# A change to a kernel

A Trainium2 kernel in raw Bass. Each change is traced through the code before it is run; then its result is given, and at the end why.

## The kernel

This version passes the check below. Parts that the changes do not touch are left out, as marked.

~~~python
from contextlib import ExitStack
import concourse.bass as bass
from concourse import mybir
P = 128
BANK = 512
ALU = mybir.AluOpType
ACT = mybir.ActivationFunctionType
AX = mybir.AxisListType
F32 = mybir.dt.float32
F16 = mybir.dt.float16
BF16 = mybir.dt.bfloat16
I32 = mybir.dt.int32
# ... lines 13 to 18 left out
H_SCALE = 8.0
ADJ_SCALE = 256.0
SUP_SCALE = 64.0
class Tile:
    def __init__(self, half, odd):
        self.half, self.odd = half, odd
        self.n = half * 2 + odd
        self.fixed = isinstance(half, int)
    def __add__(self, k):
        return Tile(self.half + (self.odd + k) // 2, (self.odd + k) % 2)
    def within(self, a, b):
        return not self.fixed or a <= self.n < b
def fixed(n):
    return Tile(n // 2, n % 2)
def over_tiles(eng, step, first, loop, tail, end):
    for n in range(first, loop):
        step(fixed(n))
    if tail > loop:
        with eng.Fori(loop // 2, tail // 2) as i:
            step(Tile(i, 0))
            step(Tile(i, 1))
    for n in range(tail, end):
        step(fixed(n))
def wait(eng, sem, count):
    if not isinstance(count, int) or count > 0:
        eng.wait_ge(sem, count)
# ... lines 45 to 55 stand in the diff
    LAST = N - (T - 1) * P
    assert D == BANK and T % 2 == 0 and T >= 12 and 96 < LAST < P
    with ExitStack() as ctx:
        def sb(name, shape, dt):
            return ctx.enter_context(nc.sbuf_tensor(name, shape, dt))
        NP = T * P
        mem = {
            "x1": sb("x1", [P, T, D], F32),
            "sup": sb("sup", [P, T * D], F32),
            "work": sb("work", [P, 4 * NP], F32),
            "ident": sb("ident", [P, P], F32),
# ... lines 67 to 97 stand in the diff
        def sem(name):
            return ctx.enter_context(nc.semaphore(name))
        x1, ident, ones, bias = mem["x1"], mem["ident"], mem["ones"], mem["bias"]
        rstd, nmr, rows_out, h, flag = mem["rstd"], mem["nmr"], mem["rows_out"], mem["h"], mem["flag"]
        sup = [mem["sup"][:, k * T * D // 2:(k + 1) * T * D // 2].bitcast(F16)
               .rearrange("p (t d) -> p t d", d=D) for k in range(2)]
        sup_hi, sup_lo = sup
        work = mem["work"]
        adj_raw = [work[:, k * NP:(k + 1) * NP] for k in range(2)]
# ... lines 107 to 114 stand in the diff
        hT_lo = mem["hT"][:, 2 * D:4 * D].rearrange("p (k d) -> p k d", k=2)
        bn6 = sb("bn6", [P, 2, 6], F32)
        mv = sb("mv", [P, 2, 2], F32)
        ve = sb("ve", [P, 2], F32)
# ... lines 119 to 129 stand in the diff
        w_in = sem("w_in")
        bias_in = sem("bias_in")
        padded = sem("padded")
        blank = sem("blank")
        ident_done = sem("ident_done")
        ones_done = sem("ones_done")
        w_hi_done = sem("w_hi_done")
        w_lo_done = sem("w_lo_done")
        linked = sem("linked")
# ... lines 139 to 141 left out
        h_done = sem("h_done")
        hT_done = sem("hT_done")
        hhi_done = sem("hhi_done")
        hlo_done = sem("hlo_done")
        sup_done = sem("sup_done")
# ... lines 147 to 155 stand in the diff
        h2_done = sem("h2_done")
        rows_done = sem("rows_done")
        row_ones = sem("row_ones")
# ... lines 159 to 171 stand in the diff
            load_x(fixed(0))
            load_x(fixed(1))
            sp.dma_start(w_raw, w0.rearrange("(c p) n -> p c n", p=P)).then_inc(w_in, 16)
# ... lines 175 to 198 stand in the diff
        @block.gpsimd
        def _(pool):
            nc.gpsimd.memset(ident[:], 0.0).then_inc(blank, 1)
            pool.wait_ge(blank, 1)
            nc.gpsimd.affine_select(out=ident[:], in_=ident[:], compare_op=ALU.not_equal, fill=1.0, base=0,
                                    pattern=[[-1, P]], channel_multiplier=1).then_inc(ident_done, 1)
            pool.wait_ge(bias_in, 16)
            def add_bias(t):
                pool.wait_ge(h_done, t.n + 1)
                nc.gpsimd.tensor_tensor(x1[:, t.n, :], x1[:, t.n, :], bias[:], ALU.add).then_inc(bias_added, 1)
            def add_rows(t):
# ... lines 210 to 215 stand in the diff
        def _(act):
            def root(n, count):
                act.wait_ge(var_done, count)
                nc.scalar.activation(sd[:, 0:n], ve[:, 0:n], ACT.Sqrt).then_inc(root_done, 1)
            def normalize(t):
                act.wait_ge(stat_done, t.half + 1)
                wait(act, hT_done, t.n - 1)
                nc.scalar.activation(h[:, t.odd, :], x1[:, t.n, :], ACT.Relu, bias=nmr[:, bass.ds(t.n, 1)],
                                     scale=rstd[:, bass.ds(t.n, 1)]).then_inc(h_done, 1)
# ... lines 225 to 256 stand in the diff
                nc.scalar.activation(rows_out[:, t.odd, :], x1[:, t.n, :], ACT.Relu,
# ... lines 258 to 271 stand in the diff
        def _(dve):
            def link(ins, count):
                ins.then_inc(linked, 1)
                dve.wait_ge(linked, count)
            def hold():
                nc.vector.memset(held[:], 0.0)
            def statistics(first, n, base):
                hold()
                for k in range(n):
                    ins = nc.vector.bn_stats(bn6[:, k, :], x1[:, first.n + k, :])
                link(ins, base + 1)
                hold()
                for k in range(n):
                    ins = nc.vector.bn_aggr(mv[:, k, :], bn6[:, k, :])
                link(ins, base + 2)
                nc.vector.tensor_scalar(ve[:, 0:n], mv[:, 0:n, 1], EPS, None, ALU.add).then_inc(var_done, 1)
            def scales(first, n, base, count):
                dve.wait_ge(root_done, count)
                link(nc.vector.reciprocal(r0[:, 0:n], sd[:, 0:n]), base + 3)
                link(nc.vector.tensor_tensor(r1[:, 0:n], r0[:, 0:n], r0[:, 0:n], ALU.mult), base + 4)
                link(nc.vector.tensor_tensor(r1[:, 0:n], r1[:, 0:n], ve[:, 0:n], ALU.mult), base + 5)
                link(nc.vector.tensor_scalar(r1[:, 0:n], r1[:, 0:n], -0.5, 1.5, ALU.mult, ALU.add), base + 6)
                link(nc.vector.tensor_tensor(rstd[:, bass.ds(first.n, n)], r0[:, 0:n], r1[:, 0:n], ALU.mult),
                     base + 7)
                nc.vector.scalar_tensor_tensor(out=nmr[:, bass.ds(first.n, n)], in0=mv[:, 0:n, 0], scalar=-1.0,
                                               in1=rstd[:, bass.ds(first.n, n)], op0=ALU.mult,
                                               op1=ALU.mult).then_inc(stat_done, 1)
            LINKS = 7
            nc.vector.memset(x1[96:P, T - 1, :], 0.0)
            for k in range(2):
                ins = nc.vector.memset(adj_raw[k][:, N:NP], 0.0)
            ins.then_inc(padded, 1)
# ... lines 304 to 374 stand in the diff
        @block.tensor
        def _(pe):
            def transpose_h(t):
                pe.wait_ge(h_done, t.n + 1)
                wait(pe, hlo_done, t.n - 1)
                for c in range(C):
                    mm = nc.tensor.transpose(ps_hT[t.odd][:, c * P:(c + 1) * P], h[:, t.odd, c * P:(c + 1) * P],
                                             ident[:])
                mm.then_inc(hT_done, 1)
            def times_w(t):
                pe.wait_ge(hlo_done, t.n + 1)
# ... lines 386 to 417 stand in the diff
                if s.within(-1, T - 1):
                    transpose_h(s + 1)
                if s.fixed and s.n == 0:
# ... lines 421 to 442 stand in the diff
    NP = T * P
    LAST = N - (T - 1) * P
    DK = D // HEADS
    E = pairs.shape[0]
    EROWS = max(r for r in range(1, P + 1) if E % r == 0)
    ECOLS = E // EROWS
    COLS = [(c, min(BANK, NP - c)) for c in range(0, NP, BANK)]
    assert N * N < 1 << 24
    assert DK == 64
    with ExitStack() as ctx:
        def sb(name, shape, dt):
            return ctx.enter_context(nc.sbuf_tensor(name, shape, dt))
        def sem(name):
            return ctx.enter_context(nc.semaphore(name))
        x1, ident, ones = mem["x1"], mem["ident"], mem["ones"]
        rstd, nmr = mem["rstd"], mem["nmr"]
# ... lines 459 to 465 stand in the diff
        x1_tile = mem["h"][:, 1, :]
        h2T = mem["hT"][:, 0:2 * D].bitcast(F32)
        qT = mem["hT"][:, 2 * D:4 * D].bitcast(F32)
        wide = [x1[:].rearrange("p t d -> p (t d)")[:, k * NP:(k + 1) * NP] for k in range(4)]
        bias_of, scale_of, score, factor = wide
        off_diag = mem["bias"][:, 0:P]
        diag = mem["bias"][:, P:2 * P]
        meanT = mem["bias"][:, 2 * P:3 * P]
        bqT = sb("bqT", [P, C], F32)
        bkT = sb("bkT", [P, C], F32)
        pair_ids = sb("pair_ids", [EROWS, ECOLS, 2], I32)
        places = sb("places", [EROWS, ECOLS], U32)
        place = sb("place", [EROWS, 1], U32)
        held = sb("held_scatter", [P, 1], F32)
        top = sb("top", [P, 1], F32)
        minus_top = sb("minus_top", [P, 1], F32)
        total = sb("total", [P, 1], F32)
        share = sb("share", [P, 1], F32)
# ... lines 484 to 490 stand in the diff
        wT_done = sem("wT_done")
        wT_kept = sem("wT_kept")
        h2_made = sem("h2_made")
        h2_kept = sem("h2_kept")
        h2T_done = sem("h2T_done")
        h2T_kept = sem("h2T_kept")
# ... lines 497 to 508 left out
        qh_kept = sem("qh_kept")
# ... lines 510 to 515 left out
        exp_done = sem("exp_done")
        factor_done = sem("factor_done")
        meanT_done = sem("meanT_done")
        meanT_kept = sem("meanT_kept")
        mean_used = sem("mean_used")
# ... lines 521 to 526 stand in the diff
        def _(sp):
            sp.dma_start(pair_ids[:], pairs.rearrange("(p c) k -> p c k", p=EROWS)).then_inc(small_in, 16)
            for k in range(C):
                sp.dma_start(bqT[:, k:k + 1], bq.rearrange("(c p a) -> c p a", p=P, a=1)[k]).then_inc(small_in, 16)
                sp.dma_start(bkT[:, k:k + 1], bk.rearrange("(c p a) -> c p a", p=P, a=1)[k]).then_inc(small_in, 16)
            sp.dma_start(x1_dram[0:(T - 1) * P, :].rearrange("(t p) d -> p t d", p=P),
                         x1[:, 0:T - 1, :]).then_inc(x1_saved, 16)
            sp.dma_start(x1_dram[(T - 1) * P:N, :], x1[0:LAST, T - 1, :]).then_inc(x1_saved, 16)
            for n in range(2 * C):
                w = wk if n < C else wq
                wait(sp, wT_done, n)
                sp.dma_start(w_rows, w[(n % C) * P:(n % C + 1) * P, :]).then_inc(w_rows_in, 16)
            sp.wait_ge(wide_clear, 1)
            with sp.Fori(0, T - 1) as t:
                sp.dma_start(listed_rows[bass.ds(t * P, P), :], score[:, 0:N]).then_inc(zeros_stored, 16)
            sp.dma_start(listed_rows[(T - 1) * P:N, :], score[0:LAST, 0:N]).then_inc(zeros_stored, 16)
            sp.wait_ge(zeros_stored, 16 * T)
            sp.wait_ge(scattered, 16 * ECOLS)
            def tile(t, rows):
                wait(sp, result_done, t)
                for a, b in row_parts(rows):
                    at = bass.ds(t * P + a, b - a)
                    sp.dma_start(bias_of[a:b, 0:N], adj[at, :]).then_inc(tile_in, 16)
                    sp.dma_start(scale_of[a:b, 0:N], listed_rows[at, :]).then_inc(tile_in, 16)
                    sp.dma_start(x1_tile[a:b, :], x1_dram[at, :]).then_inc(tile_in, 16)
                sp.wait_ge(result_done, t + 1)
                for a, b in row_parts(rows):
                    sp.dma_start(out[bass.ds(t * P + a, b - a), :], result[a:b, :]).then_inc(result_stored, 16)
# ... lines 555 to 558 left out
            sp.wait_ge(result_stored, 16 * (T - 1 + len(row_parts(LAST))))
        @block.gpsimd
        def _(pool):
# ... lines 562 to 564 left out
            for block_, fill in ((off_diag, 0.0), (diag, SELF_SCORE)):
                ins = nc.gpsimd.affine_select(out=block_, in_=block_, compare_op=ALU.not_equal, fill=fill, base=0,
                                              pattern=[[-1, P]], channel_multiplier=1)
            ins.then_inc(diag_done, 1)
            pool.wait_ge(places_done, 1)
            pool.wait_ge(zeros_stored, 16 * T)
            def scatter(j):
                wait(pool, scattered, j * 16)
                nc.gpsimd.tensor_copy(place[:], places[:, bass.ds(j, 1)]).then_inc(place_done, 1)
                pool.wait_ge(place_done, j + 1)
                nc.gpsimd.tensor_tensor(held[:], ones[:], ones[:], ALU.mult)
                nc.gpsimd.indirect_dma_start(out=listed_dram, in_=ones[0:EROWS, :], in_offset=None,
                                             out_offset=bass.IndirectOffsetOnAxis(ap=place[:], axis=0)
# ... lines 578 to 583 left out
        def _(act):
            def make_h2(t):
                wait(act, h2T_done, t)
                wait(act, h2_kept, t)
                nc.scalar.activation(h2_tile, x1[:, t, :], ACT.Relu, bias=nmr[:, bass.ds(t, 1)],
                                     scale=rstd[:, bass.ds(t, 1)]).then_inc(h2_made, 1)
                act.wait_ge(h2_made, t + 1)
                nc.scalar.activation(h2[:, t, :], h2_tile, ACT.Copy).then_inc(h2_kept, 1)
# ... lines 592 to 594 left out
            def tile(t):
                act.wait_ge(qh_done, t)
                nc.scalar.activation(h2_tile, h2[:, t, :], ACT.Copy).then_inc(q_tile, 1)
                for head in range(HEADS):
                    act.wait_ge(top_done, t * HEADS + head + 1)
# ... lines 600 to 605 stand in the diff
        def _(dve):
            for n in range(2 * C):
# ... lines 608 to 621 stand in the diff
                                                  bkT[:, c:c + 1], None, ALU.add)
                ins.then_inc(k_kept, 1)
            keep_k(0)
            with dve.Fori(1, T) as t:
                keep_k(t)
            dve.wait_ge(x1_saved, 32)
            dve.wait_ge(h2_kept, T)
            nc.vector.memset(x1[:], 0.0).then_inc(wide_clear, 1)
# ... lines 630 to 632 left out
            def tile(t, loads):
                made = [0]
                def link(ins):
                    made[0] += 1
                    ins.then_inc(chain, 1)
# ... lines 638 to 644 stand in the diff
                    ins = nc.vector.tensor_scalar(qT[:, c * P:(c + 1) * P], ps_P[:, c * P:(c + 1) * P],
                                                  bqT[:, c:c + 1], None, ALU.add)
                ins.then_inc(q_kept, 1)
                dve.wait_ge(tile_in, loads)
                link(nc.vector.tensor_scalar(bias_of, bias_of, 1.0, None, ALU.is_equal))
                link(nc.vector.scalar_tensor_tensor(out=scale_of, in0=scale_of, scalar=float(DK) ** -0.5,
                                                    in1=bias_of, op0=ALU.mult, op1=ALU.mult))
                link(nc.vector.tensor_scalar(bias_of, bias_of, -1.0, MASKED, ALU.add, ALU.mult))
                here = bass.ds(t * P, P)
                nc.vector.tensor_tensor(scale_of[:, here], scale_of[:, here], off_diag, ALU.mult)
                link(nc.vector.tensor_tensor(bias_of[:, here], bias_of[:, here], off_diag, ALU.mult))
                link(nc.vector.tensor_tensor(bias_of[:, here], bias_of[:, here], diag, ALU.add))
# ... lines 657 to 663 stand in the diff
                    link(nc.vector.tensor_tensor(score, score, bias_of, ALU.add))
                    link(nc.vector.tensor_reduce(top[:], score, AX.X, ALU.max))
                    nc.vector.tensor_scalar(minus_top[:], top[:], -1.0, None, ALU.mult).then_inc(top_done, 1)
                    dve.wait_ge(exp_done, t * HEADS + head + 1)
                    link(nc.vector.reciprocal(share[:], total[:]))
                    link(nc.vector.tensor_scalar(share[:], share[:], 1.0 / HEADS, None, ALU.mult))
                    if head == 0:
                        ins = nc.vector.tensor_scalar(factor, score, share[:], None, ALU.mult)
                    else:
                        ins = nc.vector.scalar_tensor_tensor(out=factor, in0=score, scalar=share[:], in1=factor,
                                                             op0=ALU.mult, op1=ALU.add)
                    ins.then_inc(factor_done, 1)
                    dve.wait_ge(factor_done, t * HEADS + head + 1)
                for j in range(T):
                    dve.wait_ge(meanT_done, t * T + j + 1)
                    wait(dve, mean_used, t * T + j)
# ... lines 680 to 686 stand in the diff
            tile(T - 1, 16 * LOADS * (T - 1 + len(row_parts(LAST))))
        @block.tensor
        def _(pe):
            for n in range(2 * C):
                pe.wait_ge(w_rows_in, 16 * (n + 1))
                wait(pe, wT_kept, n)
                for c in range(C):
                    mm = nc.tensor.transpose(ps_T[:, c * P:(c + 1) * P], w_rows[:, c * P:(c + 1) * P], ident[:])
                mm.then_inc(wT_done, 1)
            pe.wait_ge(wT_kept, 2 * C)
            def transpose_h2(done):
                for c in range(C):
                    mm = nc.tensor.transpose(ps_T[:, c * P:(c + 1) * P], h2_tile[:, c * P:(c + 1) * P], ident[:])
                mm.then_inc(done, 1)
            def project(wT, done):
                for c in range(C):
                    for k in range(C):
                        mm = nc.tensor.matmul(ps_P[:, c * P:(c + 1) * P], wT[:, k, c * P:(c + 1) * P],
                                              h2T[:, k * P:(k + 1) * P], start=(k == 0), stop=(k == C - 1))
                mm.then_inc(done, 1)
            def keys(t):
                pe.wait_ge(h2_made, t + 1)
                wait(pe, h2T_kept, t)
                transpose_h2(h2T_done)
                pe.wait_ge(h2T_kept, t + 1)
                wait(pe, k_kept, t)
# ... lines 713 to 717 left out
            pe.wait_ge(h2_kept, T)
            def tile(t):
                pe.wait_ge(q_tile, t + 1)
                wait(pe, qh_kept, t)
                transpose_h2(qh_done)
                pe.wait_ge(qh_kept, t + 1)
                wait(pe, q_kept, t)
                project(wqT, q_done)
                pe.wait_ge(q_kept, t + 1)
                for head in range(HEADS):
# ... lines 728 to 734 stand in the diff
                    wait(pe, meanT_kept, t * T + j)
                    nc.tensor.transpose(ps_M[:, 0:P], factor[:, j * P:(j + 1) * P], ident[:]).then_inc(meanT_done, 1)
# ... lines 737 to 743 stand in the diff
                tile(t)
_INS = ['x', 'adj', 'L0_gnn_weight', 'L0_gnn_bias', 'L1_gnn_rel_pair_index', 'L1_gnn_Wq', 'L1_gnn_bq',
        'L1_gnn_Wk', 'L1_gnn_bk']
def kernel(**inputs):
    import numpy as _np
# ... lines 749 to 753 left out
    for name in _INS:
        a = _np.ascontiguousarray(inputs[name])
        arrays[f"in_{name}_dram"] = a
        args.append(nc.dram_tensor(f"in_{name}_dram", a.shape, _mybir.dt.from_np(a.dtype), kind="ExternalInput").ap())
    args.append(nc.dram_tensor("out_0_dram", inputs['x'].shape, _mybir.dt.float32, kind="ExternalOutput").ap())
# ... lines 759 to 761 left out
~~~

## The check

Each version is built for the chip and then run in the instruction-level simulator with its race detector on. The run must end, and the outputs must be finite and agree with the reference within bounds. A version can fail by a data race, a semaphore race, a deadlock, NaN or inf, wrong values, a read of memory that it has not written, or a refusal by the build. The simulator fills memory that was never written with NaN and refuses most reads of bytes that still belong to an earlier tile.

## Change 1, to the kernel above

~~~diff
--- before.py
+++ after.py
@@ -45,11 +45,6 @@
 def row_parts(rows):
     full = rows - rows % 16
     return [(a, b) for a, b in ((0, full), (full, rows)) if b > a]
-def groups_of(blocks):
-    n = -(-blocks // 4)
-    n += n % 2
-    sizes = [blocks // n + (k < blocks % n) for k in range(n)]
-    return [(sum(sizes[:k]), sizes[k]) for k in range(n)]
 def gnn_kernel(nc, x, adj, w0, b0, pairs, wq, bq, wk, bk, out):
     N, D = x.shape
     T = -(-N // P)
@@ -67,31 +62,28 @@
             "ones": sb("ones", [P, 1], F32),
             "rstd": sb("rstd", [P, T], F32),
             "nmr": sb("nmr", [P, T], F32),
-            "weights": sb("weights", [P, 8 * D], F32),
+            "halves": sb("halves", [P, NP], F32),
+            "weights": sb("weights", [P, 4 * D], F32),
             "rows_out": sb("rows_out", [P, 2, D], F32),
             "h": sb("h", [P, 2, D], F32),
             "hT": sb("hT", [P, 4 * D], F16),
             "bias": sb("bias", [P, D], F32),
             "flag": sb("flag", [1, 1], I32),
         }
-        banks = [ctx.enter_context(nc.psum_tensor(f"bank{k}", [P, BANK], F32)) for k in range(8)]
-        layer0_and_diagonal(nc, mem, banks, x, adj, w0, b0, out)
+        psum = ctx.enter_context(nc.psum_tensor("psum", [P, 8, BANK], F32))
+        layer0_and_diagonal(nc, mem, psum, x, adj, w0, b0, out)
         ones_found = nc.values_load(mem["flag"][0:1, 0:1], min_val=0, max_val=P * NP)
         with nc.If(ones_found > 0):
-            attention_layer(nc, mem, banks, adj, pairs, wq, bq, wk, bk, out)
-def layer0_and_diagonal(nc, mem, banks, x, adj, w0, b0, out):
+            attention_layer(nc, mem, psum, adj, pairs, wq, bq, wk, bk, out)
+def layer0_and_diagonal(nc, mem, psum, x, adj, w0, b0, out):
     N, D = x.shape
     C = D // P
     T = -(-N // P)
     NP = T * P
     LAST = N - (T - 1) * P
-    GROUPS = groups_of(T)
-    G = len(GROUPS)
-    FIRST, LOOP = -4, 2
-    TAIL = T - 6
-    EARLY = {}
-    for g in range(G):
-        EARLY.setdefault(TAIL + g * 6 // G, []).append(g)
+    HALVES = 2
+    S_STEPS = (-4, 2, T - 4, T + 1)
+    M_STEPS = (-1, 2, T - 4, T)
     with ExitStack() as ctx:
         def sb(name, shape, dt):
             return ctx.enter_context(nc.sbuf_tensor(name, shape, dt))
@@ -107,8 +99,10 @@
         at = [work[:, (2 + k) * NP:(3 + k) * NP].bitcast(F16) for k in range(2)]
         at_hi = [a[:, 0:NP] for a in at]
         at_lo = [a[:, NP:2 * NP] for a in at]
-        w_raw = mem["weights"][:, 0:C * D].rearrange("p (c d) -> p c d", c=C)
-        w_halves = mem["weights"][:, C * D:2 * C * D].bitcast(F16)
+        nat_hi, nat_lo = (mem["halves"][:, k * NP // 2:(k + 1) * NP // 2].bitcast(F16) for k in range(2))
+        w_raw = adj_raw[1][:, 0:C * D].rearrange("p (c d) -> p c d", c=C)
+        scaled0 = work[:, 3 * NP:4 * NP]
+        w_halves = mem["weights"][:].bitcast(F16)
         w_hi = w_halves[:, 0:C * D].rearrange("p (c d) -> p c d", c=C)
         w_lo = w_halves[:, C * D:2 * C * D].rearrange("p (c d) -> p c d", c=C)
         hT_hi = mem["hT"][:, 0:2 * D].rearrange("p (k d) -> p k d", k=2)
@@ -119,11 +113,12 @@
         sd = sb("sd", [P, 2], F32)
         r0 = sb("r0", [P, 2], F32)
         r1 = sb("r1", [P, 2], F32)
-        is_one = sb("is_one", [P, max(n for _, n in GROUPS) * P], BF16)
-        ones_seen = sb("ones_seen", [P, T * G], F32)
+        ones_seen = sb("ones_seen", [P, T * HALVES], F32)
         held = sb("held", [P, 1], F32)
         ones_of_row = sb("ones_of_row", [P, 1], F32)
-        ps_hT, ps_sup, ps_adj, ps_acc = banks[0:2], banks[2:4], banks[4:6], banks[6:8]
+        ps_hT, ps_sup, ps_acc = ([psum[:, b + k, :] for k in range(2)] for b in (0, 2, 4))
+        ps_flag = psum[0:1, 6, 0:1]
+        is_one = psum[:, 0:4, :].rearrange("p b n -> p (b n)")[:, 0:NP // HALVES]
         x_in = [sem(f"x_in{k}") for k in range(2)]
         adj_in = [sem(f"adj_in{k}") for k in range(2)]
         stored = [sem(f"stored{k}") for k in range(2)]
@@ -147,9 +142,11 @@
         shi_done = sem("shi_done")
         slo_done = sem("slo_done")
         bias_added = sem("bias_added")
-        adjT_done = sem("adjT_done")
+        scaled0_done = sem("scaled0_done")
         ahi_done = sem("ahi_done")
         alo_done = sem("alo_done")
+        hiT_in = [sem(f"hiT_in{k}") for k in range(2)]
+        loT_in = [sem(f"loT_in{k}") for k in range(2)]
         counted = sem("counted")
         acc_done = sem("acc_done")
         x1_done = sem("x1_done")
@@ -159,13 +156,15 @@
         all_ones = sem("all_ones")
         flag_done = sem("flag_done")
         block = ctx.enter_context(nc.Block())
+        def last(t):
+            return t.fixed and t.n == T - 1
         def parts(t):
-            return row_parts(LAST if t.fixed and t.n == T - 1 else P)
+            return row_parts(LAST if last(t) else P)
         @block.sync
         def _(sp):
             def load_x(t):
                 wait(sp, x_in[t.odd], t.half * 16)
-                if t.fixed and t.n == T - 1:
+                if last(t):
                     sp.wait_ge(padded, 1)
                 for a, b in parts(t):
                     sp.dma_start(x1[a:b, t.n, :], x[bass.ds(t.n * P + a, b - a), :]).then_inc(x_in[t.odd], 16)
@@ -175,24 +174,35 @@
             sp.dma_start(bias[:], b0.rearrange("(a d) -> a d", a=1).broadcast_to([P, D])).then_inc(bias_in, 16)
             over_tiles(sp, load_x, 2, 2, T - 2, T)
             def load_adj(t):
-                wait(sp, adjT_done, (t.n - 1) * G)
-                wait(sp, counted, (t.n - 1) * G)
                 for a, b in parts(t):
                     sp.dma_start(adj_raw[t.odd][a:b, 0:N],
                                  adj[bass.ds(t.n * P + a, b - a), :]).then_inc(adj_in[t.odd], 16)
+            def transpose_adj(t):
+                before, through = (c if t.fixed else sp.snap(c) for c in (t.n - 1, t.n + 1))
+                for made, halves, slots, landed in ((ahi_done, nat_hi, at_hi, hiT_in), (alo_done, nat_lo, at_lo, loT_in)):
+                    sp.wait_ge(padded, 1)
+                    wait(sp, acc_done, before)
+                    sp.wait_ge(made, through)
+                    sp.dma_start_transpose(slots[t.odd].rearrange("p (j i) -> p j i", i=P),
+                                           halves).then_inc(landed[t.odd], 16)
             def store(t):
                 sp.wait_ge(rows_done, t.n + 1)
                 for a, b in parts(t):
                     sp.dma_start(out[bass.ds(t.n * P + a, b - a), :],
                                  rows_out[a:b, t.odd, :]).then_inc(stored[t.odd], 16)
+            sp.wait_ge(padded, 1)
             load_adj(fixed(0))
+            sp.wait_ge(w_lo_done, 1)
             load_adj(fixed(1))
             def step(m):
-                if m.within(0, T - 2):
-                    load_adj(m + 2)
+                if m.within(-1, T - 1):
+                    transpose_adj(m + 1)
+                if m.within(-1, T - 3):
+                    sp.wait_ge(counted, (m.n + 2) * HALVES)
+                    load_adj(m + 3)
                 if m.within(1, T):
                     store(m + -1)
-            over_tiles(sp, step, 0, 2, T - 4, T)
+            over_tiles(sp, step, *M_STEPS)
             store(fixed(T - 1))
             sp.wait_ge(stored[0], 16 * (T // 2))
             sp.wait_ge(stored[1], 16 * (T // 2 - 1 + len(row_parts(LAST))))
@@ -210,6 +220,12 @@
                 pool.wait_ge(h2_done, t.n + 1)
                 nc.gpsimd.tensor_tensor(rows_out[:, t.odd, :], rows_out[:, t.odd, :], x1[:, t.n, :],
                                         ALU.add).then_inc(rows_done, 1)
+            pool.wait_ge(adj_in[0], 16)
+            nc.gpsimd.tensor_scalar(scaled0, adj_raw[0], ADJ_SCALE, None, ALU.mult).then_inc(scaled0_done, 1)
+            pool.wait_ge(scaled0_done, 1)
+            nc.gpsimd.tensor_copy(nat_hi, scaled0).then_inc(ahi_done, 1)
+            pool.wait_ge(ahi_done, 1)
+            nc.gpsimd.tensor_tensor(nat_lo, scaled0, nat_hi, ALU.subtract).then_inc(alo_done, 1)
             over_tiles(pool, add_bias, 0, 0, T, T)
             over_tiles(pool, add_rows, 0, 0, T, T)
         @block.scalar
@@ -225,32 +241,29 @@
             def h_high(t):
                 act.wait_ge(hT_done, t.n + 1)
                 wait(act, sup_done, t.n - 1)
-                nc.scalar.activation(hT_hi[:, t.odd, :], ps_hT[t.odd][:], ACT.Copy,
+                nc.scalar.activation(hT_hi[:, t.odd, :], ps_hT[t.odd], ACT.Copy,
                                      scale=H_SCALE).then_inc(hhi_done, 1)
             def sup_high(t):
                 act.wait_ge(sup_done, t.n + 1)
-                nc.scalar.activation(sup_hi[:, t.n, :], ps_sup[t.odd][:], ACT.Copy,
+                nc.scalar.activation(sup_hi[:, t.n, :], ps_sup[t.odd], ACT.Copy,
                                      scale=SUP_SCALE / (W_SCALE * H_SCALE)).then_inc(shi_done, 1)
-            def adj_high(t, g):
-                b, n = GROUPS[g]
-                act.wait_ge(adjT_done, t.n * G + g + 1)
-                nc.scalar.activation(at_hi[t.odd][:, b * P:(b + n) * P], ps_adj[g % 2][:, 0:n * P], ACT.Copy,
-                                     scale=ADJ_SCALE).then_inc(ahi_done, 1)
+            def adj_high(t):
+                act.wait_ge(adj_in[t.odd], 16 * (t.half + 1) if not last(t) else 16 * (t.half + len(parts(t))))
+                act.wait_ge(hiT_in[1 - t.odd], 16 * (t + 1).half)
+                nc.scalar.activation(nat_hi, adj_raw[t.odd], ACT.Copy, scale=ADJ_SCALE).then_inc(ahi_done, 1)
             def step(s):
-                if s.within(-2, T - 2):
-                    normalize(s + 2)
                 if s.within(-1, T - 1):
                     h_high(s + 1)
-                if s.within(0, T):
-                    sup_high(s)
+                if s.within(1, T + 1):
+                    sup_high(s + -1)
+                if s.within(-3, T - 3):
+                    normalize(s + 3)
                 if s.odd == 0 and s.within(-4, T - 4):
                     root(2, s.half + 3)
-                for g in EARLY.get(s.n, []) if s.fixed else []:
-                    adj_high(fixed(0), g)
-                if s.fixed and s.n == FIRST:
+                if s.fixed and s.n == -4:
                     act.wait_ge(w_in, 16)
                     nc.scalar.activation(w_hi, w_raw, ACT.Copy, scale=W_SCALE).then_inc(w_hi_done, 1)
-            over_tiles(act, step, FIRST, LOOP, TAIL, T)
+            over_tiles(act, step, *S_STEPS)
             def normalize_x1(t):
                 act.wait_ge(stat_done, T // 2 + t.n + 1)
                 wait(act, stored[t.odd], t.half * 16)
@@ -258,14 +271,12 @@
                                      bias=nmr[:, bass.ds(t.n, 1)],
                                      scale=rstd[:, bass.ds(t.n, 1)]).then_inc(h2_done, 1)
             def step2(m):
-                for g in range(G):
-                    if m.within(0, T - 1):
-                        adj_high(m + 1, g)
-                    if g == 1 and m.within(1, T):
-                        root(1, (m + -1).n + T // 2 + 1)
-                    if g == 3 and m.within(1, T):
-                        normalize_x1(m + -1)
-            over_tiles(act, step2, 0, 2, T - 2, T)
+                if m.within(1, T):
+                    root(1, (m + -1).n + T // 2 + 1)
+                    normalize_x1(m + -1)
+                if m.within(-1, T - 2):
+                    adj_high(m + 2)
+            over_tiles(act, step2, *M_STEPS)
             root(1, T + T // 2)
             normalize_x1(fixed(T - 1))
         @block.vector
@@ -304,71 +315,71 @@
             nc.vector.memset(ones[:], 1.0).then_inc(ones_done, 1)
             def h_low(t):
                 dve.wait_ge(hhi_done, t.n + 1)
-                nc.vector.scalar_tensor_tensor(out=hT_lo[:, t.odd, :], in0=ps_hT[t.odd][:], scalar=H_SCALE,
+                nc.vector.scalar_tensor_tensor(out=hT_lo[:, t.odd, :], in0=ps_hT[t.odd], scalar=H_SCALE,
                                                in1=hT_hi[:, t.odd, :], op0=ALU.mult,
                                                op1=ALU.subtract).then_inc(hlo_done, 1)
             def sup_low(t):
                 dve.wait_ge(shi_done, t.n + 1)
-                nc.vector.scalar_tensor_tensor(out=sup_lo[:, t.n, :], in0=ps_sup[t.odd][:],
+                nc.vector.scalar_tensor_tensor(out=sup_lo[:, t.n, :], in0=ps_sup[t.odd],
                                                scalar=SUP_SCALE / (W_SCALE * H_SCALE), in1=sup_hi[:, t.n, :],
                                                op0=ALU.mult, op1=ALU.subtract).then_inc(slo_done, 1)
-            def adj_low(t, g):
-                b, n = GROUPS[g]
-                dve.wait_ge(ahi_done, t.n * G + g + 1)
-                nc.vector.scalar_tensor_tensor(out=at_lo[t.odd][:, b * P:(b + n) * P], in0=ps_adj[g % 2][:, 0:n * P],
-                                               scalar=ADJ_SCALE, in1=at_hi[t.odd][:, b * P:(b + n) * P],
+            def adj_low(t):
+                dve.wait_ge(ahi_done, t.n + 1)
+                dve.wait_ge(loT_in[1 - t.odd], 16 * (t + 1).half)
+                nc.vector.scalar_tensor_tensor(out=nat_lo, in0=adj_raw[t.odd], scalar=ADJ_SCALE, in1=nat_hi,
                                                op0=ALU.mult, op1=ALU.subtract).then_inc(alo_done, 1)
-                wait(dve, counted, t.n * G + g)
-                nc.vector.tensor_scalar(is_one[:, 0:n * P], adj_raw[t.odd][:, b * P:(b + n) * P], 1.0, 0.0,
-                                        ALU.is_equal, ALU.add,
-                                        accum_out=ones_seen[:, bass.ds(t.n * G + g, 1)]).then_inc(counted, 1)
+            def count_ones(t):
+                for k in range(HALVES):
+                    wait(dve, counted, t.n * HALVES + k)
+                    nc.vector.tensor_scalar(is_one, adj_raw[t.odd][:, k * NP // 2:(k + 1) * NP // 2], 1.0, 0.0,
+                                            ALU.is_equal, ALU.add,
+                                            accum_out=ones_seen[:, bass.ds(t.n * HALVES + k, 1)]
+                                            ).then_inc(counted, 1)
             def step(s):
+                if s.within(-1, T - 1):
+                    h_low(s + 1)
+                if s.within(1, T + 1):
+                    sup_low(s + -1)
                 if s.odd == 0 and s.within(-4, T - 4):
                     pair = s + 4
                     dve.wait_ge(x_in[0], 16 * pair.half + 16)
                     dve.wait_ge(x_in[1], 16 * (pair.half + 1) if not (pair.fixed and pair.n == T - 2)
                                 else 16 * (pair.half + len(row_parts(LAST))))
                     statistics(pair, 2, pair.half * LINKS)
-                if s.within(-1, T - 1):
-                    h_low(s + 1)
-                if s.within(0, T):
-                    sup_low(s)
-                if s.odd == 1 and s.within(-3, T - 3):
-                    pair = s + 3
+                if s.odd == 0 and s.within(-4, T - 4):
                     scales(pair, 2, pair.half * LINKS, pair.half + 1)
-                for g in EARLY.get(s.n, []) if s.fixed else []:
-                    adj_low(fixed(0), g)
-                if s.fixed and s.n == FIRST:
+                if s.fixed and s.n == -4:
                     dve.wait_ge(w_hi_done, 1)
                     nc.vector.scalar_tensor_tensor(out=w_lo, in0=w_raw, scalar=W_SCALE, in1=w_hi, op0=ALU.mult,
                                                    op1=ALU.subtract).then_inc(w_lo_done, 1)
-            over_tiles(dve, step, FIRST, LOOP, TAIL, T)
+            over_tiles(dve, step, *S_STEPS)
             def links_before(t):
                 return (t.n + T // 2) * LINKS
             def finish(t):
                 dve.wait_ge(acc_done, t.n + 1)
-                nc.vector.scalar_tensor_tensor(out=x1[:, t.n, :], in0=ps_acc[t.odd][:],
+                nc.vector.scalar_tensor_tensor(out=x1[:, t.n, :], in0=ps_acc[t.odd],
                                                scalar=1.0 / (ADJ_SCALE * SUP_SCALE), in1=x1[:, t.n, :],
                                                op0=ALU.mult, op1=ALU.add).then_inc(x1_done, 1)
                 dve.wait_ge(x1_done, t.n + 1)
                 statistics(t, 1, links_before(t))
             dve.wait_ge(bias_added, T)
             def step2(m):
-                for g in range(G):
-                    if m.within(0, T - 1):
-                        adj_low(m + 1, g)
-                    if g == 0 and m.within(1, T):
-                        finish(m + -1)
-                    if g == 2 and m.within(1, T):
-                        t = m + -1
-                        scales(t, 1, links_before(t), t.n + T // 2 + 1)
+                if m.within(1, T):
+                    t = m + -1
+                    finish(t)
+                    scales(t, 1, links_before(t), t.n + T // 2 + 1)
+                if m.fixed and m.n == -1:
+                    count_ones(fixed(0))
+                if m.within(-1, T - 2):
+                    adj_low(m + 2)
+                    count_ones(m + 2)
                 if m.fixed and m.n == T - 2:
-                    dve.wait_ge(counted, T * G)
+                    dve.wait_ge(counted, T * HALVES)
                     nc.vector.tensor_reduce(ones_of_row[:], ones_seen[:], AX.X, ALU.add).then_inc(row_ones, 1)
                 if m.fixed and m.n == T - 1:
                     dve.wait_ge(all_ones, 1)
-                    nc.vector.tensor_copy(flag[0:1, 0:1], ps_adj[0][0:1, 0:1]).then_inc(flag_done, 1)
-            over_tiles(dve, step2, 0, 2, T - 2, T)
+                    nc.vector.tensor_copy(flag[0:1, 0:1], ps_flag).then_inc(flag_done, 1)
+            over_tiles(dve, step2, *M_STEPS)
             t = fixed(T - 1)
             finish(t)
             scales(t, 1, links_before(t), T + T // 2)
@@ -386,32 +397,22 @@
                 wait(pe, slo_done, t.n - 1)
                 for c in range(C):
                     hi, lo = (v[:, t.odd, c * P:(c + 1) * P] for v in (hT_hi, hT_lo))
-                    nc.tensor.matmul(ps_sup[t.odd][:], hi, w_hi[:, c, :], start=(c == 0), stop=False)
-                    nc.tensor.matmul(ps_sup[t.odd][:], hi, w_lo[:, c, :], start=False, stop=False)
-                    mm = nc.tensor.matmul(ps_sup[t.odd][:], lo, w_hi[:, c, :], start=False, stop=(c == C - 1))
+                    nc.tensor.matmul(ps_sup[t.odd], hi, w_hi[:, c, :], start=(c == 0), stop=False)
+                    nc.tensor.matmul(ps_sup[t.odd], hi, w_lo[:, c, :], start=False, stop=False)
+                    mm = nc.tensor.matmul(ps_sup[t.odd], lo, w_hi[:, c, :], start=False, stop=(c == C - 1))
                 mm.then_inc(sup_done, 1)
-            def transpose_adj(t, g):
-                b, n = GROUPS[g]
-                if g == 0:
-                    tiles = t.half + 1 if not (t.fixed and t.n == T - 1) else t.half + len(row_parts(LAST))
-                    pe.wait_ge(adj_in[t.odd], tiles * 16)
-                wait(pe, alo_done, t.n * G + g - 1)
-                for k in range(n):
-                    mm = nc.tensor.transpose(ps_adj[g % 2][:, k * P:(k + 1) * P],
-                                             adj_raw[t.odd][:, (b + k) * P:(b + k + 1) * P], ident[:])
-                mm.then_inc(adjT_done, 1)
-            def times_support(t, g):
-                b, n = GROUPS[g]
-                if g == 0:
-                    wait(pe, x1_done, t.n - 1)
-                pe.wait_ge(alo_done, t.n * G + g + 1)
-                for j in range(b, b + n):
-                    hi, lo = (v[t.odd][:, j * P:(j + 1) * P] for v in (at_hi, at_lo))
-                    nc.tensor.matmul(ps_acc[t.odd][:], hi, sup_hi[:, j, :], start=(j == 0), stop=False)
-                    nc.tensor.matmul(ps_acc[t.odd][:], hi, sup_lo[:, j, :], start=False, stop=False)
-                    mm = nc.tensor.matmul(ps_acc[t.odd][:], lo, sup_hi[:, j, :], start=False, stop=(j == T - 1))
-                if g == G - 1:
-                    mm.then_inc(acc_done, 1)
+            def times_support(t):
+                wait(pe, x1_done, t.n - 1)
+                pe.wait_ge(hiT_in[t.odd], 16 * (t.half + 1))
+                for j in range(T):
+                    hi = at_hi[t.odd][:, j * P:(j + 1) * P]
+                    nc.tensor.matmul(ps_acc[t.odd], hi, sup_hi[:, j, :], start=(j == 0), stop=False)
+                    nc.tensor.matmul(ps_acc[t.odd], hi, sup_lo[:, j, :], start=False, stop=False)
+                pe.wait_ge(loT_in[t.odd], 16 * (t.half + 1))
+                for j in range(T):
+                    lo = at_lo[t.odd][:, j * P:(j + 1) * P]
+                    mm = nc.tensor.matmul(ps_acc[t.odd], lo, sup_hi[:, j, :], start=False, stop=(j == T - 1))
+                mm.then_inc(acc_done, 1)
             pe.wait_ge(ident_done, 1)
             pe.wait_ge(padded, 1)
             def step(s):
@@ -421,22 +422,17 @@
                     pe.wait_ge(w_lo_done, 1)
                 if s.within(0, T):
                     times_w(s)
-                for g in EARLY.get(s.n, []) if s.fixed else []:
-                    transpose_adj(fixed(0), g)
-            over_tiles(pe, step, FIRST, LOOP, TAIL, T)
+            over_tiles(pe, step, *S_STEPS)
             pe.wait_ge(slo_done, T)
             def step2(m):
-                for g in range(G):
-                    if m.within(0, T - 1):
-                        transpose_adj(m + 1, g)
-                    times_support(m, g)
-                    if g == 0 and m.fixed and m.n == T - 1:
-                        pe.wait_ge(ones_done, 1)
-                        pe.wait_ge(row_ones, 1)
-                        nc.tensor.matmul(ps_adj[0][0:1, 0:1], ones_of_row[:], ones[:], start=True,
-                                         stop=True).then_inc(all_ones, 1)
-            over_tiles(pe, step2, 0, 2, T - 2, T)
-def attention_layer(nc, mem, banks, adj, pairs, wq, bq, wk, bk, out):
+                if m.within(0, T):
+                    times_support(m)
+                if m.fixed and m.n == T - 2:
+                    pe.wait_ge(ones_done, 1)
+                    pe.wait_ge(row_ones, 1)
+                    nc.tensor.matmul(ps_flag, ones_of_row[:], ones[:], start=True, stop=True).then_inc(all_ones, 1)
+            over_tiles(pe, step2, *M_STEPS)
+def attention_layer(nc, mem, psum, adj, pairs, wq, bq, wk, bk, out):
     N, D = out.shape
     C = D // P
     T = -(-N // P)
@@ -459,7 +455,7 @@
         h2 = mem["sup"][:].rearrange("p (t d) -> p t d", d=D)
         kT = mem["work"][:].rearrange("p (c n) -> p c n", c=C)
         wkT = mem["weights"][:, 0:C * D].rearrange("p (c d) -> p c d", c=C)
-        wqT = mem["weights"][:, C * D:2 * C * D].rearrange("p (c d) -> p c d", c=C)
+        wqT = mem["halves"][:, 0:C * D].rearrange("p (c d) -> p c d", c=C)
         w_rows = mem["rows_out"][:, 0, :]
         result = mem["rows_out"][:, 1, :]
         h2_tile = mem["h"][:, 0, :]
@@ -484,7 +480,8 @@
         x1_dram = nc.dram_tensor("x1_rows", [N, D], F32).ap()
         listed_dram = nc.dram_tensor("listed_pairs", [N * N, 1], F32).ap()
         listed_rows = listed_dram.rearrange("(r c) a -> r (c a)", c=N)
-        ps_T, ps_P, ps_S, ps_M, ps_O = banks[0], banks[1], banks[2:4], banks[4], banks[5]
+        ps_T, ps_P, ps_M, ps_O = (psum[:, b, :] for b in (0, 1, 4, 5))
+        ps_S = [psum[:, 2 + k, :] for k in range(2)]
         small_in = sem("small_in")
         x1_saved = sem("x1_saved")
         w_rows_in = sem("w_rows_in")
@@ -521,6 +518,8 @@
         product_done = sem("product_done")
         result_done = sem("result_done")
         result_stored = sem("result_stored")
+        def dots(head, k):
+            return ps_S[(head * len(COLS) + k) % 2]
         LOADS = 3
         block = ctx.enter_context(nc.Block())
         @block.sync
@@ -600,6 +599,7 @@
                     nc.scalar.activation(score[:, :], score[:, :], ACT.Exp, bias=minus_top[:], scale=1.0,
                                          accum_out=total[:]).then_inc(exp_done, 1)
             act.wait_ge(h2T_done, T)
+            act.wait_ge(h2_kept, T)
             with act.Fori(0, T) as t:
                 tile(t)
         @block.vector
@@ -608,14 +608,14 @@
                 dve.wait_ge(wT_done, n + 1)
                 wT, oc = (wkT, n) if n < C else (wqT, n - C)
                 nc.vector.tensor_copy(wT[:, :, oc * P:(oc + 1) * P],
-                                      ps_T[:].rearrange("p (c n) -> p c n", c=C)).then_inc(wT_kept, 1)
+                                      ps_T.rearrange("p (c n) -> p c n", c=C)).then_inc(wT_kept, 1)
             dve.wait_ge(small_in, 16 * (1 + 2 * C))
             nc.vector.scalar_tensor_tensor(out=places[:], in0=pair_ids[:, :, 0], scalar=float(N),
                                            in1=pair_ids[:, :, 1], op0=ALU.mult, op1=ALU.add).then_inc(places_done, 1)
             def keep_k(t):
                 dve.wait_ge(h2T_done, t + 1)
                 wait(dve, k_done, t)
-                nc.vector.tensor_copy(h2T, ps_T[:]).then_inc(h2T_kept, 1)
+                nc.vector.tensor_copy(h2T, ps_T).then_inc(h2T_kept, 1)
                 dve.wait_ge(k_done, t + 1)
                 for c in range(C):
                     ins = nc.vector.tensor_scalar(kT[:, c, bass.ds(t * P, P)], ps_P[:, c * P:(c + 1) * P],
@@ -638,7 +638,7 @@
                     dve.wait_ge(chain, t * LINKS + made[0])
                 dve.wait_ge(qh_done, t + 1)
                 wait(dve, q_done, t)
-                nc.vector.tensor_copy(h2T, ps_T[:]).then_inc(qh_kept, 1)
+                nc.vector.tensor_copy(h2T, ps_T).then_inc(qh_kept, 1)
                 dve.wait_ge(q_done, t + 1)
                 wait(dve, dots_done, t * HEADS * len(COLS))
                 for c in range(C):
@@ -657,7 +657,7 @@
                 for head in range(HEADS):
                     for k, (c, n) in enumerate(COLS):
                         dve.wait_ge(dots_done, (t * HEADS + head) * len(COLS) + k + 1)
-                        ins = nc.vector.tensor_tensor(score[:, c:c + n], ps_S[k % 2][:, 0:n], scale_of[:, c:c + n],
+                        ins = nc.vector.tensor_tensor(score[:, c:c + n], dots(head, k)[:, 0:n], scale_of[:, c:c + n],
                                                       ALU.mult)
                         ins.then_inc(dots_used, 1)
                     dve.wait_ge(dots_used, (t * HEADS + head + 1) * len(COLS))
@@ -680,7 +680,7 @@
                     nc.vector.tensor_copy(meanT, ps_M[:, 0:P]).then_inc(meanT_kept, 1)
                 dve.wait_ge(mean_used, (t + 1) * T)
                 wait(dve, result_stored, t * 16)
-                nc.vector.tensor_tensor(result, ps_O[:], x1_tile, ALU.add).then_inc(result_done, 1)
+                nc.vector.tensor_tensor(result, ps_O, x1_tile, ALU.add).then_inc(result_done, 1)
             tile(0, 16 * LOADS)
             with dve.Fori(1, T - 1) as t:
                 tile(t, (t + 1) * 16 * LOADS)
@@ -728,7 +728,7 @@
                     c, lanes = head * DK // P, slice(head * DK % P, head * DK % P + DK)
                     for k, (col, n) in enumerate(COLS):
                         wait(pe, dots_used, (t * HEADS + head) * len(COLS) + k - 1)
-                        nc.tensor.matmul(ps_S[k % 2][:, 0:n], qT[lanes, c * P:(c + 1) * P],
+                        nc.tensor.matmul(dots(head, k)[:, 0:n], qT[lanes, c * P:(c + 1) * P],
                                          kT[lanes, c, col:col + n], start=True, stop=True).then_inc(dots_done, 1)
                 pe.wait_ge(factor_done, (t + 1) * HEADS)
                 for j in range(T):
@@ -737,7 +737,7 @@
                     pe.wait_ge(meanT_kept, t * T + j + 1)
                     if j == 0:
                         wait(pe, result_done, t)
-                    mm = nc.tensor.matmul(ps_O[:], meanT, h2[:, j, :], start=(j == 0), stop=(j == T - 1))
+                    mm = nc.tensor.matmul(ps_O, meanT, h2[:, j, :], start=(j == 0), stop=(j == T - 1))
                     mm.then_inc(mean_used, 1)
             tile(0)
             with pe.Fori(1, T) as t:
~~~

### Trace

1. Hunks in order.
 - `groups_of` goes. `halves` [P, NP] is added, `weights` shrinks to 4·D, and one `psum` tensor replaces the eight banks.
 - `GROUPS`/`EARLY` go. `S_STEPS = (-4, 2, T - 4, T + 1)` and `M_STEPS = (-1, 2, T - 4, T)` replace them.
 - `nat_hi`/`nat_lo` lie in `halves`, `w_raw` in `adj_raw[1]`, `scaled0` in `at[1]`. `is_one` moves to banks 0-3 and `ps_flag` to bank 6.
 - Semaphores: `adjT_done` goes; `scaled0_done`, `hiT_in`, `loT_in` arrive.
 - SP: adjacency loads and DMA transposes. Pool: split of tile 0. ACT and DVE: splits of later tiles, counting, reordered steps. PE: matmuls only.
 - Attention: `wqT` in `halves`, `dots()` alternates banks, and an `h2_kept` wait is added.

2. Space. `halves` adds 512·T bytes per partition; `weights` gives back 8192 and `is_one` up to 1024. T is not printed, so no total can be formed. `is_one` holds NP/2 fp32, at most 2048 for T up to 32, and N·N < 2^24 keeps T there. `w_raw` and `wqT` need NP ≥ 2048; at T = 16 `w_raw` would also meet the memset of `adj_raw[1][:, N:NP]`. N is not shown, so nothing is concluded from this.

3. Operand rules. The DMA transpose moves F16 from SBUF to SBUF, 128 partitions, issued from SP only. The Trainium skill's DMA page allows 2-byte dtypes on HWDGE and warns only of two transposing streams; there is one stream here. `is_one` is an fp32 DVE write to PSUM, which is legal. Banks 0-3 are finished by then: DVE itself ran `sup_low(T-1)` behind `shi_done`, after `sup_done`.

4. ACT phase 1, first trips. s=-4: `root(2, 1)`, then `w_hi`. DVE at -4: statistics, `scales(..., 1)`, then `w_hi_done`. ACT takes `root` first, so no cycle. s=-3 and -2: `normalize` of tiles 0 and 1 with `stat_done` 1. s=-1: `h_high(0)` needs PE's transpose at step -1, which needs `h_done` 1. s=0: `normalize(3)` needs `stat_done` 2, made by DVE at step -2. PE `times_w(t)` needs `slo_done` t-1, which DVE makes at step t-1. No deadlock.

5. DVE phase 1, last trips. `over_tiles` runs `Fori(1, (T - 4) // 2)`, so the last loop pair is s = T-6 and T-5. Take T = 22: i runs 1..8, s = 16 and 17. At s = 16, `pair = s + 4` is tile 20 = T-2, but it is a loop tile with `fixed` False. Does the special count still apply?
 - The code tests `not (pair.fixed and pair.n == T - 2)`, true here, so the wait is `16 * (pair.half + 1)` = 176.
 - The first fixed tail step is s = T-4, which `s.within(-4, T - 4)` excludes. The special branch never runs.
 - With the old TAIL = T-6, s = T-6 was fixed and the branch did run.

6. What the count leaves out. `load_x(T-1)` issues `parts(t)`. With 96 < LAST < 128 there are two parts unless LAST is 112. Each adds 16 to `x_in[1]`, which ends at 16·(T/2+1) = 192. The wait for 176 needs only 16 of those 32 increments. Then `statistics(pair, 2, ...)` runs `bn_stats` on all 128 partitions of `x1[:, T-1, :]`. The remaining DMA's write of its rows is ordered with that read by nothing. By the DMA page, two DMAs in flight on one semaphore can fill each other's count. The loads may well have landed already, but no order says so. `padded` orders only the memset against the load. This is a finding unless LAST = 112.

7. Other tail checks of that kind. Loads of m+3 inside the M loop reach T-2 at m = T-5; T-1 is loaded at the fixed m = T-4. `adj_high(T-1)` comes at the fixed m = T-3. These use the right counts.

8. `nat_hi`, first trips. Pool writes it for tile 0 and then reads it for `nat_lo`. ACT overwrites it in `adj_high(1)` at m=-1 after `adj_in[1]` ≥ 16 and `hiT_in[0]` ≥ 16. Does either imply `alo_done` ≥ 1? The hi transpose waits on `padded` ≥ 1 and `ahi_done` ≥ 1, and `load_adj(1)` is older. ACT's other waits in phase 1 come from PE, DVE and the `w_in` load, none of which waits on Pool's subtract. Nothing printed orders this pair, though Pool is probably long finished.

9. m=0: `adj_high(2)` waits `adj_in[0]` ≥ 32 (loaded after `counted` ≥ 2, which is `count_ones(0)`) and `hiT_in[1]` ≥ 16 (issued after `ahi_done` ≥ 2). DVE's `adj_low(1)` reads `nat_hi` after `count_ones(0)`, so neither wait covers it. ACT may write tile 2's high half while DVE still reads tile 1's. This is a second missing order.

10. Middle trip, m=5: ACT first runs `root` on `var_done` of tile 4. DVE makes that after `adj_low(6)` from step m=4, so `adj_high(7)` follows the read of `nat_hi`. The gap is confined to m=-1 and m=0.

11. `scaled0` against the transpose into `at_hi[1]`: SP passes `alo_done` ≥ 1 before it issues tile 0's lo transpose, hence before any transpose of tile 1. Ordered. `nat_lo` is guarded by `loT_in`. `at` slots are guarded by `acc_done` t-1. `w_raw` is guarded by `w_lo_done`.

12. Attention. `dots()` alternates across heads, and `dots_used` -1 fits that alternation. `wqT` in `halves` is written after the last transposes, whose data PE has consumed.

13. Weighing. The short `x_in[1]` wait is met first, followed by the unordered `nat_hi` write. The first could also be reported as a semaphore ambiguity, since either part can meet it. Both leave two accesses to SBUF bytes with no order, so a data race is the forecast.

Verdict before the run: it fails with a data race (chance of passing: 6 in 100).

### Result

The version failed with a semaphore race.

~~~text
SemaphoreRace: DVE (I-724) waits for semaphore $101 x_in1 >= 208, which can be met by SP (I-101) (incremented it to 208) and also by SP (I-102) (incremented it to 224): on hardware the wait may pass after either.
~~~

## Trying a fix

Steps 5 and 6 found this: 208 is `16 * (pair.half + 1)` with half 12, so T is 26, and I-101 and I-102 are likely the two parts. `S_STEPS` must end its loop at T-6. Steps 8 and 9 found the `nat_hi` gap, mended too.

~~~diff
--- before.py
+++ after.py
@@ -83,5 +83,5 @@
     LAST = N - (T - 1) * P
     HALVES = 2
-    S_STEPS = (-4, 2, T - 4, T + 1)
+    S_STEPS = (-4, 2, T - 6, T + 1)
     M_STEPS = (-1, 2, T - 4, T)
     with ExitStack() as ctx:
@@ -251,4 +251,5 @@
                 act.wait_ge(adj_in[t.odd], 16 * (t.half + 1) if not last(t) else 16 * (t.half + len(parts(t))))
                 act.wait_ge(hiT_in[1 - t.odd], 16 * (t + 1).half)
+                act.wait_ge(alo_done, t.n)
                 nc.scalar.activation(nat_hi, adj_raw[t.odd], ACT.Copy, scale=ADJ_SCALE).then_inc(ahi_done, 1)
             def step(s):
~~~

The pair T-2 now comes at a fixed step, so DVE waits for 224, the full count of both parts. ACT waits until `alo_done` counts every tile before its own: Pool's for tile 0, DVE's from the step before, so no cycle arises. The loop bounds stay even and the guards hold for its steps. The remaining risk is a fault of the adjacency phase or the attention layer that the early stop hid; a pass is likely. Chance of passing: 80 in 100.

The patched version failed with a data race.

~~~text
RaceCondition: Single-core race (core 0)
WRITE(psum) without proper synchronization with prior op READ(psum) which is DVE instruction #225, but this WRITE is only synchronized with DVE instructions through #224.
Prior Instruction I-882 : DVE TensorScalarPtr wait:S[shi_done]>=25 out=[dt.float16@sup_set+25600:[[26624, 128], [1, 512]]] in=[dt.float32@psum_set+1024:[[4096, 128], [1, 512]], 0.125, dt.float16@sup_set+12288:[[26624, 128], [1, 512]]] op0=AluOpType.mult reverse0=False op1=AluOpType.subtract reverse1=False apply_transpose=False is_tensor_scalar_addr=False is_scalar_tensor_tensor=True is_tensor_tensor_scan=False negate_second_output=False  update:S[slo_done]++1
[cut]
~~~

### A second try, on top of the first

The `x_in1` fault is gone, and one it hid shows. I-882 is `sup_low(24)`, DVE #225, still reading bank 2. The text is cut before the writer, but after it only `count_ones(0)` writes that bank, through `is_one` in banks 0-3. `sup_low(25)` follows through `shi_done` 26, hence PE's `times_w(25)`, which waits for `slo_done` 24; that covers `sup_low(23)`, likely #224, and nothing later. `bias_added` adds no later DVE instruction, and `wait(dve, counted, 0)` emits nothing. The hunk that moved `is_one` into PSUM set it off. Step 3 took DVE's program order for enough. A repair must make DVE wait for its own last two support reads; `slo_done` at T counts them, once, before the second loop.

~~~diff
--- before.py
+++ after.py
@@ -365,4 +365,5 @@
                 statistics(t, 1, links_before(t))
             dve.wait_ge(bias_added, T)
+            dve.wait_ge(slo_done, T)
             def step2(m):
                 if m.within(1, T):
~~~

`slo_done` reaches T only when `sup_low(T-1)` has completed, so both outstanding reads precede the first `is_one` write. DVE alone increments it, and all increments stand earlier in its stream, so neither a deadlock nor an ambiguous count follows. Later counts wait on `counted`; `nat_lo` and the statistics tiles are ordered through transposes and links. What remains is the part that has not yet run to its end, above all the tail and the attention layer. Chance of passing: 82 in 100.

The patched version passed the check.

The pass confirms the three repairs together, not on a chip; no run tested `act.wait_ge(alo_done, t.n)` alone, and no message reported that fault. The patch keeps the change. "only `count_ones(0)` writes that bank" is false: later `count_ones(t)` and the attention's `dots()` write it too; `count_ones(0)` is the first of them. "A repair must make DVE wait" is too strong: bytes of its own for `is_one`, as before the change, would also remove that conflict. "likely" marks guesses at instruction numbers.

## Why change 1 failed

Where DMAs add 16 each to one semaphore, a wait that has to show a load landed is safe only if each increment it leaves out is ordered after the wait, or after the increments it counted. The two parts of `load_x(T-1)` meet neither condition. Before the change `TAIL = T - 6` kept the pair's step fixed.

The second rule is the detector's: a VectorE write needs a wait or an explicit drain after an earlier VectorE instruction's read of the same bytes, even on one engine. Before the change `is_one` had its own SBUF tensor. No run shows whether a chip, where the VectorE queue is first-in first-out, would meet this second fault.

On a chip the first fault could do harm: `bn_stats` reads all of `x1[:, T-1, :]`, and the Trainium skill's DMA page says that DMAs in flight on one semaphore can fill each other's count before all data lands. Not run.

The trace in hindsight. Steps 5 and 6 reached the cause of the first failure. Step 13 went wrong. It noted that the fault "could also be reported as a semaphore ambiguity, since either part can meet it" and still forecast a data race. The check lists "a semaphore race" apart from "a data race", and the ambiguity lies in the wait itself, ahead of the `bn_stats` that follows it.

Steps 8 and 9 found another fault, the ACT write of `nat_hi` against the reads by Pool and by `adj_low(1)`. No run reported it. The patched version closes it with `act.wait_ge(alo_done, t.n)`: value 1 covers Pool's subtract, value 2 covers `adj_low(1)`.

Step 3 went wrong too. It called banks 0-3 "finished by then" because DVE itself had run `sup_low(T-1)`, and the second run reported a race there. It should have looked for a wait that counts DVE's own last reads; `bias_added` counts none of them, and the patched version adds `dve.wait_ge(slo_done, T)`. Its "warns only of two transposing streams" is not right either: the DMA page also warns of transposes beside remote writes between cores, of which the printed code has none.

To carry over. When a change moves the boundary between a loop and its fixed tail, recheck each special case guarded by `fixed`, with its offset from the step index. If the lost case is a larger wait for a split DMA whose parts nothing orders, expect the wait itself to be reported as ambiguous. When a buffer moves onto bytes that the same engine read before, look for a wait or an explicit drain that orders those reads before the new write, directly or through other engines; program order alone does not pass this check.
